# A change to a kernel

A Trainium2 kernel in raw Bass. Each change is traced through the code before it is run; then its result is given, and at the end why.

## The inputs

From the reference program:

~~~python
kernel_name = 'mk_recurrent_d1_jaxref_r2_e43003'
_drawn_inputs = setup_inputs
def setup_inputs(seed: int=0):
    np.random.seed(seed)
    _w = jnp.asarray
    def _L0_attn_setup():
        import jax, jax.numpy as jnp
        import numpy as np
        B, C, L = (64, 256, 2048)
        key = jax.random.key(seed)
        x = jax.random.normal(key, (B, C, L), dtype=jnp.float32)
        return {'x': x}
    _L0_attn_in = _L0_attn_setup()
    def _L0_ffn_setup():
        import jax, jax.numpy as jnp
        import numpy as np
        def sparsemax(z):
            E = z.shape[-1]
            z_sorted = -jnp.sort(-z, axis=-1)
            z_cum = jnp.cumsum(z_sorted, axis=-1)
            k = jnp.arange(1, E + 1, dtype=z.dtype)
            support = 1.0 + k * z_sorted > z_cum
            k_z = jnp.sum(support, axis=-1, keepdims=True)
            tau_sum = jnp.take_along_axis(z_cum, k_z.astype(jnp.int32) - 1, axis=-1)
            tau = (tau_sum - 1.0) / k_z.astype(z.dtype)
            return jnp.maximum(z - tau, 0.0)
        key = jax.random.key(seed)
        ks = jax.random.split(key, 6)
        B, S, D_IN, D_OUT, E, R = (8, 1024, 2048, 2048, 8, 16)
        x = jax.random.normal(ks[0], (B, S, D_IN), dtype=jnp.float32)
        W_base = jax.random.normal(ks[1], (D_OUT, D_IN), dtype=jnp.float32) * D_IN ** (-0.5)
        b_base = jax.random.normal(ks[2], (D_OUT,), dtype=jnp.float32) * 0.01
        W_router = jax.random.normal(ks[3], (E, D_IN), dtype=jnp.float32) * D_IN ** (-0.5)
        b_router = jnp.zeros((E,), dtype=jnp.float32)
        lora_A = jax.random.normal(ks[4], (E, D_IN, R), dtype=jnp.float32) * D_IN ** (-0.5)
        lora_B = jnp.zeros((E, R, D_OUT), dtype=jnp.float32)
        return {'x': x, 'W_base': W_base, 'b_base': b_base, 'W_router': W_router, 'b_router': b_router, 'lora_A': lora_A, 'lora_B': lora_B}
    _L0_ffn_in = _L0_ffn_setup()
    _d = {'L0_attn_x': _L0_attn_in['x'], 'L0_ffn_W_base': _L0_ffn_in['W_base'], 'L0_ffn_b_base': _L0_ffn_in['b_base'], 'L0_ffn_W_router': _L0_ffn_in['W_router'], 'L0_ffn_b_router': _L0_ffn_in['b_router'], 'L0_ffn_lora_A': _L0_ffn_in['lora_A'], 'L0_ffn_lora_B': _L0_ffn_in['lora_B']}
    _x0 = _d['L0_attn_x']
    _d['L0_attn_x'] = jax.random.normal(jax.random.fold_in(jax.random.key(seed), 1), (2, 2048, 2048), dtype=_x0.dtype)
    del _x0
    return _d
def setup_inputs(seed=0):
    import zlib
    import numpy as np
    out = dict(_drawn_inputs(seed))
    spreads = {'L0_ffn_b_router': (0.0, 0.658), 'L0_ffn_lora_B': (0.0, 0.1)}
    factors = {'L0_ffn_b_base': 8.0}
    for name, (base, spread) in spreads.items():
        noise = np.random.default_rng([zlib.crc32(name.encode()), seed]).standard_normal(out[name].shape)
        drawn = base * np.exp(spread * noise) if base else spread * noise
        out[name] = jnp.asarray(drawn.astype(out[name].dtype))
    for name, factor in factors.items():
        out[name] = (out[name] * factor).astype(out[name].dtype)
    return out
~~~

## The kernel

This version passes the check below. Parts that the changes do not touch are left out, as marked.

~~~python
def build(nc, x, W, b_base, Wr, b_router, lora_A, lora_B, out, g_dram):
    from contextlib import ExitStack
    import concourse.bass as bass
    from concourse import mybir
    F32, F16, BF16, U32 = mybir.dt.float32, mybir.dt.float16, mybir.dt.bfloat16, mybir.dt.uint32
    ALU = mybir.AluOpType
    ACT = mybir.ActivationFunctionType
    AX = mybir.AxisListType
    ds = bass.ds
    P = 128
    _, C, L = x.shape
    O = W.shape[0]
    E, _, R = lora_A.shape
    ER = E * R
    KB = L // P
    CH = 512
    NQ = L // CH
    BPQ = CH // P
    HALF = KB // 2
    PAIRS = C // P
    AUG = ER + E
    XS = 2.0 ** 8
    EPS = 1e-5
    AHEAD = 1
    EXP = 1 << 23
    B_PAIRS = 8
    B_STATS = PAIRS // B_PAIRS
    D_STEPS = B_PAIRS
    D_PAIRS = (PAIRS - B_PAIRS) // D_STEPS
    B_TILES = 2 * B_PAIRS
    WT = O // P
    IT_A, IT_R, IT_AT, IT_W = 0, 1, 2, 3
    ITEMS = IT_W + WT
    G_X0 = 0
    G_A = G_X0 + 4
    G_X1 = G_A + 4
    G_AT = G_X1 + 4
    G_W = G_AT + 4
    G_X2 = G_W + 4 * WT
    TB = G_X2 - 4 * 2
    HB = TB - 4
    PX = 8
    xr = x.rearrange("b c l -> (b c) l")
    outr = out.rearrange("b c l -> (b c) l")
    with ExitStack() as ctx:
        def sb(name, shape, dt):
            return ctx.enter_context(nc.sbuf_tensor(name, shape, dt))
        def sem(name):
            return ctx.enter_context(nc.semaphore(name))
        w_hi = sb("w_hi", [P, KB, O], F16)
        w_lo = sb("w_lo", [P, KB, O], F16)
        a_hi = sb("a_hi", [P, KB, AUG], F16)
        a_lo = sb("a_lo", [P, KB, AUG], F16)
        b_lora = sb("b_lora", [ER, O], F32)
        unscale = sb("unscale", [P, O], BF16)
        bias = sb("bias", [P, O], F32)
# ... lines 57 to 60 left out
        xc = sb("xc", [P, 2, CH], F32)
        zs = sb("zs", [P, 2, CH], F32)
        ident = sb("ident", [P, P], F32)
        mean = sb("mean", [P, 2, PAIRS + 1], F32)
        rs = sb("rs", [P, 2, PAIRS + 1], F32)
        rstd = sb("rstd", [P, 2, PAIRS + 1], F32)
        nmr = sb("nmr", [P, 2, PAIRS + 1], F32)
# ... lines 68 to 70 left out
        vare = sb("vare", [P, 2], F32)
        std = sb("std", [P, 2], F32)
        r2 = sb("r2", [P, 2], F32)
        l1 = sb("l1", [P, ITEMS], F32)
        eb = sb("eb", [P, ITEMS], U32)
        sc = sb("sc", [P, ITEMS], U32)
        us = sb("us", [P, ITEMS], U32)
# ... lines 78 to 92 left out
        sp_n = sb("sp_n", [P, 4], F32)
        work = sb("work", [P, 4 * L + 1024], F32)
        stage = [work[:, (2 + k) % 4 * L:((2 + k) % 4 + 1) * L] for k in range(4)]
        a_grouped = bias[:, :]
        diag = [work[:, 4 * L + k * CH:4 * L + (k + 1) * CH] for k in range(2)]
        acc = [work[:, n * L:(n + 1) * L] for n in range(2)]
        xp = [work[:, (2 + n) * L:(3 + n) * L] for n in range(2)]
# ... lines 100 to 106 left out
        zb = [ctx.enter_context(nc.psum_tensor(f"zb{k}", [P, CH], F32)) for k in range(4)]
        tp = [ctx.enter_context(nc.psum_tensor(f"tp{k}", [P, CH], F32)) for k in range(2)]
        hb = ctx.enter_context(nc.psum_tensor("hb", [P, CH], F32))
        hwb = ctx.enter_context(nc.psum_tensor("hwb", [P, CH], F32))
        s_const = sem("s_const")
        s_ident = sem("s_ident")
        s_x0 = sem("s_x0")
        s_item = [sem(f"s_item{k}") for k in range(4)]
        s_ag = sem("s_ag")
        s_l1 = sem("s_l1")
        s_scaled = sem("s_scaled")
        s_at = sem("s_at")
# ... lines 119 to 123 left out
        s_rowu = sem("s_rowu")
        s_var = sem("s_var")
        s_std = sem("s_std")
        s_rstd = sem("s_rstd")
        s_xc = [sem(f"s_xc{k}") for k in range(2)]
        s_xn = sem("s_xn")
        s_tp = sem("s_tp")
# ... lines 131 to 135 left out
        s_hwT = sem("s_hwT")
# ... lines 137 to 139 left out
        s_gst = [sem(f"s_gst{k}") for k in range(2)]
        s_xp = sem("s_xp")
        s_xnp = sem("s_xnp")
        s_acc = sem("s_acc")
# ... lines 144 to 150 left out
        TILES_D = 2 * D_PAIRS
# ... lines 152 to 161 left out
        UNITS = len(units)
# ... lines 163 to 167 left out
        def tile_of(i, t):
            return B_TILES + TILES_D * i + t, B_PAIRS + D_PAIRS * i + t // 2, t % 2
        def next_of(j, n):
            return (j, 1) if n == 0 else (j + 1, 0)
        def rows(n, j):
            return ds(j * P + n * C, P)
        def cols(q):
            return slice(q * CH, (q + 1) * CH)
        def unit_place(i, u):
# ... lines 177 to 181 left out
        block = ctx.enter_context(nc.Block())
        @block.sync
        def _(sp):
            raw0 = [bias[:, :], b_lora[:, :]]
            for n in range(2):
                sp.dma_start(raw0[n], xr[rows(n, 0), :]).then_inc(s_x0, 16)
            sp.dma_start(stage[IT_A].rearrange("p (e v) -> p e v", e=E),
                         lora_A.rearrange("e (p k) r -> p e (k r)", p=P)).then_inc(s_item[IT_A], 16)
            sp.dma_start(stage[IT_R][0:E, :], Wr).then_inc(s_item[IT_R], 16)
            def load_chunk(T, j, n, q, group=None):
                if group is not None:
                    sp.wait_ge(s_tp, group + 1)
                sp.dma_start(xc[:, q % 2, :], xr[rows(n, j), cols(q)]).then_inc(s_xc[q % 2], 16)
            def load_w(m):
                k = (IT_W + m) % 4
                sp.dma_start(stage[k], W[m * P:(m + 1) * P, :]).then_inc(s_item[k], 16)
            load_chunk(0, 0, 0, 0)
            load_chunk(0, 0, 0, 1)
            load_w(0)
            load_chunk(0, 0, 0, 2, G_X0)
            load_chunk(0, 0, 0, 3, G_X0 + 1)
            load_chunk(1, 0, 1, 0, G_X0 + 2)
            load_chunk(1, 0, 1, 1, G_X0 + 3)
            sp.wait_ge(s_ag, 1)
            load_w(1)
            sp.wait_ge(s_rt, 1)
            load_w(2)
            sp.wait_ge(s_var, 1)
            sp.dma_start(b_lora[:, :], lora_B.rearrange("e r o -> (e r) o")).then_inc(s_const, 16)
            sp.dma_start(bias_r[:, :], b_router.rearrange("(a e) -> a e", a=1).to_broadcast([P, E]))\
                .then_inc(s_const, 16)
            sp.wait_ge(s_tp, G_A + 4)
            sp.dma_start(bias[:, :], b_base.rearrange("(a o) -> a o", a=1).to_broadcast([P, O])).then_inc(s_const, 16)
            load_chunk(1, 0, 1, 2, G_X1)
            load_chunk(1, 0, 1, 3, G_X1 + 1)
            load_chunk(2, 1, 0, 0, G_X1 + 2)
            load_chunk(2, 1, 0, 1, G_X1 + 3)
            for m in range(3, WT):
                sp.wait_ge(s_tp, G_AT + 4 * (m - 2))
                load_w(m)
            def load_pair(p, order):
                if not isinstance(order, int) or order > 0:
                    sp.wait_ge(s_acc, AHEAD + order)
                for n in range(2):
                    sp.dma_start(xp[n], xr[rows(n, p), :]).then_inc(s_xp, 16)
            sp.wait_ge(s_tp, G_X2)
            load_pair(1, 0)
            load_chunk(2, 1, 0, 2, G_X2)
            load_chunk(2, 1, 0, 3, G_X2 + 1)
            load_pair(0, 1)
            with sp.Fori(1, B_PAIRS) as i:
                for n in range(2):
                    T = 2 * i + n
# ... lines 235 to 238 left out
            for k in range(2):
                sp.wait_ge(s_gst[k], AHEAD + 16 * B_TILES * 2)
            def load_unit(i, k, ahead=0):
                n, j, q, _ = unit_place(i, units[k])
                b = k % 2
                down = ahead * P
                sp.dma_start(xa[b], xr[down:, :][rows(n, j), cols(q)]).then_inc(s_fl[b], 16)
                sp.dma_start(xo[b], xr[down:, :][rows(1 - n, j), cols(q)]).then_inc(s_fl[b], 16)
                if units[k][0] == "early":
# ... lines 248 to 281 left out
        def _(pool):
            nc.gpsimd.memset(ident[:, :], 0.0).then_inc(s_ident, 1)
            nc.gpsimd.memset(ones[:, :], 1.0).then_inc(s_ident, 1)
            nc.gpsimd.memset(one8[:, :], 1.0).then_inc(s_ident, 1)
            for e in range(E):
                nc.gpsimd.memset(kio[:, e:e + 1], float(e + 1)).then_inc(s_ident, 1)
            for s in (s_hw, s_hwT, s_hwtp, s_z, s_acc, *s_gst, *s_out):
                nc.gpsimd.nop().then_inc(s, AHEAD)
            for tab in (mean, rs):
                nc.gpsimd.memset(tab[:, :, :], 0.0).then_inc(s_ident, 1)
            pool.wait_ge(s_ident, 5 + E)
            nc.gpsimd.affine_select(out=ident[:, :], in_=ident[:, :], compare_op=ALU.not_equal, fill=1.0,
                                    base=0, pattern=[[-1, P]], channel_multiplier=1).then_inc(s_ident, 1)
        IDENT = 6 + E
        def item_dst(w, a, m, q):
            if m >= IT_W:
                return w[:, 4 * q:4 * q + 4, (m - IT_W) * P:(m - IT_W + 1) * P]
            return a[:, 4 * q:4 * q + 4, 0:ER]
        def item_group(m):
            return G_AT if m == IT_AT else G_W + 4 * (m - IT_W)
        def x_group(T):
            return (G_X0, G_X1, G_X2)[T]
        @block.scalar
        def _(act):
            def row_sums(m):
                np_ = E if m == IT_R else P
                if m == IT_AT:
                    act.wait_ge(s_at, 1)
                else:
                    act.wait_ge(s_item[m % 4], 16 * (m // 4 + (m % 4 != IT_AT)))
                if m == IT_AT:
                    spare = a_lo[:, :, 0:ER]
                else:
                    at = (m - IT_W if m >= IT_W else WT - 1) * P
                    spare = w_lo[0:np_, :, at:at + P]
                nc.scalar.activation(spare, stage[m % 4][0:np_, :].rearrange("p (k c) -> p k c", k=KB), ACT.Abs,
                                     accum_out=l1[0:np_, m:m + 1]).then_inc(s_l1, 1)
            def root():
                nc.scalar.activation(std[:, :], vare[:, :], ACT.Sqrt).then_inc(s_std, 1)
            def evacuate(dst, bank, group):
                act.wait_ge(s_tp, group + 1)
                nc.scalar.activation(dst, tp[bank][:, :].rearrange("p (k r) -> p k r", k=4), ACT.Copy)\
                    .then_inc(s_hi, 1)
            def item_hi(m):
                for q in range(4):
                    evacuate(item_dst(w_hi, a_hi, m, q), q % 2, item_group(m) + q)
            def hi_part(n, q, group):
                evacuate(xt_hi[:, n, 4 * q:4 * q + 4, :], q % 2, group)
            def hwT_out(T, n):
                act.wait_ge(s_hwtp, AHEAD + T + 1)
                nc.scalar.activation(hwT[:, n, :], hwb[0:ER, 0:P], ACT.Copy).then_inc(s_hwT, 1)
            def silu(count, b):
                act.wait_ge(s_zb, count + 1)
                nc.scalar.activation(zs[:, b, :], zs[:, b, :], ACT.Silu).then_inc(s_g, 1)
            def store_g(count, b, n, j, q):
                act.wait_ge(s_g, count + 1)
                act.dma_start(g_dram[ds(j * P + n * B_PAIRS * P, P), cols(q)], zs[:, b, :]).then_inc(s_gst[b], 16)
            act.wait_ge(s_var, 1)
            root()
            row_sums(IT_R)
            act.wait_ge(s_rt, 1)
            nc.scalar.activation(a_hi[:, :, ER:AUG], hb[:, 0:P].rearrange("p (k e) -> p k e", e=E), ACT.Copy)\
                .then_inc(s_rhi, 1)
# ... lines 345 to 349 left out
            row_sums(IT_AT)
            item_hi(IT_AT)
            for m in range(IT_W, ITEMS):
                if m + 1 < ITEMS:
                    row_sums(m + 1)
                item_hi(m)
                c, place = divmod(m - IT_W - 4, 4)
                if c == 0 and place < 2:
                    hwT_out(place, place)
                if c >= 1 and place == 0:
                    for n in range(2):
                        silu(2 * (c - 1) + n, n)
                    for n in range(2):
                        store_g(2 * (c - 1) + n, n, n, 0, c - 1)
            def pair_root(order):
                act.wait_ge(s_var, order + 2)
                root()
            def pair_norm(order):
                act.wait_ge(s_rstd, order + 2)
                for n in range(2):
                    nc.scalar.activation(xp[n], xp[n], ACT.Identity, scale=r2[:, n:n + 1],
                                         bias=std[:, n:n + 1]).then_inc(s_xnp, 1)
            for n in range(2):
                silu(4 + n, n)
            for n in range(2):
                store_g(4 + n, n, n, 0, 2)
            pair_root(0)
            pair_norm(0)
            act.wait_ge(s_z, AHEAD + 7)
            for q in range(4):
                hi_part(0, q, G_X2 + q)
            for n in range(2):
                silu(6 + n, n)
            for n in range(2):
                store_g(6 + n, n, n, 0, 3)
            pair_root(1)
            pair_norm(1)
            with act.Fori(1, B_PAIRS) as i:
                for n in range(2):
                    T = 2 * i + n
                    p = B_STATS * i + n
                    def hi(q):
                        hi_part(1 - n, q, TB + 4 * (T + 1) + q)
                    pair_root(p)
                    pair_norm(p)
                    act.wait_ge(s_z, AHEAD + 4 * T)
                    hi(0)
                    hi(1)
# ... lines 398 to 407 left out
                    store_g(4 * T + 3, 1, n, i, 3)
            act.wait_ge(s_d, 1)
            nc.scalar.activation(ex[:, :], ex[:, :], ACT.Exp).then_inc(s_e, 1)
            def norm_unit(i, k):
# ... lines 412 to 435 left out
                    def norms(group):
                        for k in group:
                            norm_unit(i, k)
                    def hi(q):
                        hi_part(1 - n, q, TB + PX + 4 * (T + 1) + q)
# ... lines 441 to 457 left out
        def _(dve):
            v = nc.vector
            def row_stats(src):
                for n in range(2):
                    for q in range(NQ):
                        v.bn_stats(bn[:, n, q, :], src[n][:, cols(q)])
                dve.drain()
                for n in range(2):
                    v.bn_aggr(mv[:, n, :], bn[:, n, :, :])
                dve.drain()
                v.tensor_scalar(vare[:, :], mv[:, :, 1], EPS, None, ALU.add).then_inc(s_var, 1)
            def row_tables(j, count):
                dve.wait_ge(s_std, count)
                v.reciprocal(r2[:, :], std[:, :])
                dve.drain()
                v.scalar_tensor_tensor(out=std[:, :], in0=mv[:, :, 0], scalar=-1.0, in1=r2[:, :],
                                       op0=ALU.mult, op1=ALU.mult)
                v.tensor_copy(mean[:, :, ds(j, 1)].rearrange("p n a -> p (n a)"), mv[:, :, 0])
                v.tensor_scalar(rs[:, :, ds(j, 1)].rearrange("p n a -> p (n a)"), r2[:, :], XS, None, ALU.mult)
                v.tensor_copy(rstd[:, :, ds(j, 1)].rearrange("p n a -> p (n a)"), r2[:, :])
                dve.drain()
                v.tensor_copy(nmr[:, :, ds(j, 1)].rearrange("p n a -> p (n a)"), std[:, :]).then_inc(s_rstd, 1)
            def scale_item(m):
                np_ = E if m == IT_R else P
                one = slice(m, m + 1)
                dve.wait_ge(s_l1, {IT_R: 1, IT_W: 2, IT_AT: 3}.get(m, m))
                v.tensor_scalar(l1[0:np_, one], l1[0:np_, one], 2.0 ** -100, None, ALU.max)
                dve.drain()
                v.tensor_scalar(eb[0:np_, one], l1[0:np_, one].bitcast(U32), 0xFF * EXP, None, ALU.bitwise_and)
                dve.drain()
                v.tensor_scalar(sc[0:np_, one], eb[0:np_, one], -1.0, float((2 * 127 + 14) * EXP), ALU.mult, ALU.add)
                v.tensor_scalar(us[0:np_, one], eb[0:np_, one], float(-(14 + 8) * EXP), None, ALU.add)
                dve.drain()
                v.tensor_scalar(isc[0:np_, one], sc[0:np_, one].bitcast(F32), XS, None, ALU.mult)
                v.tensor_scalar(stage[m % 4][0:np_, :], stage[m % 4][0:np_, :], sc[0:np_, one].bitcast(F32), None,
                                ALU.mult).then_inc(s_scaled, 1)
            def norm_chunk(T, j, n, q):
                dve.wait_ge(s_xc[q % 2], 16 * (2 * T + q // 2 + 1))
                v.tensor_scalar(xc[:, q % 2, :], xc[:, q % 2, :], mean[:, n, ds(j, 1)], rs[:, n, ds(j, 1)],
                                ALU.subtract, ALU.mult).then_inc(s_xn, 1)
            def split(dst, hi, bank, count):
                dve.wait_ge(s_hi, count)
                v.tensor_tensor(dst, tp[bank][:, :].rearrange("p (k r) -> p k r", k=4), hi, ALU.subtract)\
                    .then_inc(s_lo, 1)
            def lo_part(n, q, count):
                split(xt_lo[:, n, 4 * q:4 * q + 4, :], xt_hi[:, n, 4 * q:4 * q + 4, :], q % 2, count)
            def item_lo(m):
                for q in range(4):
                    split(item_dst(w_lo, a_lo, m, q), item_dst(w_hi, a_hi, m, q), q % 2, item_group(m) + q + 1 - 4)
            def build_diag(slot, columns):
                for a, (col, np_) in enumerate(columns):
                    v.tensor_scalar(slot[0:np_, a * P:a * P + np_], ident[0:np_, 0:np_], col, None, ALU.mult)
                dve.drain()
                v.memset(sp_n[:, :], 0.0).then_inc(s_diag, 1)
            def build_rows(c):
                if c:
                    dve.wait_ge(s_row, 2 * c + 1)
                for k, table in enumerate((us[:, :].bitcast(F32), isc[:, :])):
                    build_diag(diag[k], [(table[:, IT_W + 4 * c + a:IT_W + 4 * c + a + 1], P) for a in range(4)])
            def read_rows(c):
                dve.wait_ge(s_row, 2 * c + 2)
                v.tensor_copy(unscale[:, cols(c)], hwb[:, :]).then_inc(s_rowu, 1)
                dve.wait_ge(s_row, 2 * c + 3)
                v.tensor_tensor(b_lora[:, cols(c)], b_lora[:, cols(c)], hb[:, :], ALU.mult).then_inc(s_rowu, 1)
            dve.wait_ge(s_x0, 32)
            row_stats([bias[:, :], b_lora[:, :]])
            dve.wait_ge(s_ident, IDENT)
            row_tables(0, 1)
            dve.drain()
            scale_item(IT_R)
            norm_chunk(0, 0, 0, 0)
            norm_chunk(0, 0, 0, 1)
            dve.wait_ge(s_item[IT_A], 16)
            v.tensor_copy(a_grouped.rearrange("p (k e r) -> p k e r", k=KB, e=E),
                          stage[IT_A].rearrange("p (e k r) -> p k e r", e=E, k=KB)).then_inc(s_ag, 1)
            dve.wait_ge(s_rhi, 1)
            v.tensor_tensor(a_lo[:, :, ER:AUG], hb[:, 0:P].rearrange("p (k e) -> p k e", e=E),
                            a_hi[:, :, ER:AUG], ALU.subtract).then_inc(s_rowu, 1)
            for q in range(4):
                lo_part(0, q, G_X0 + q + 1)
                if q < 2:
                    norm_chunk(0, 0, 0, q + 2)
            norm_chunk(1, 0, 1, 0)
            norm_chunk(1, 0, 1, 1)
            at = stage[IT_AT].rearrange("a (p k) -> a k p", k=KB)
            for q in range(4):
                dve.wait_ge(s_tp, G_A + q + 1)
                v.tensor_copy(at[:, 4 * q:4 * q + 4, :], tp[q % 2][:, :].rearrange("p (k o) -> p k o", k=4))\
                    .then_inc(s_lo, 1)
            dve.drain()
            v.memset(sp_n[:, :], 0.0).then_inc(s_at, 1)
            for q in range(4):
                lo_part(1, q, G_X1 + q + 1 - 4)
                if q < 2:
                    norm_chunk(1, 0, 1, q + 2)
            scale_item(IT_AT)
            scale_item(IT_W)
            dve.drain()
            build_diag(diag[0], [(us[:, IT_AT:IT_AT + 1].bitcast(F32), P), (us[0:E, IT_R:IT_R + 1].bitcast(F32), E)])
            item_lo(IT_AT)
            dve.wait_ge(s_row, 1)
            v.tensor_copy(unscale_aug[:, :], hb[:, 0:AUG]).then_inc(s_rowu, 1)
            dve.drain()
            def mix_h(T):
                dve.wait_ge(s_h, T + 1)
                dve.wait_ge(s_hwtp, AHEAD + T)
                v.tensor_tensor(haug[:, :], hb[:, 0:AUG], unscale_aug[:, :], ALU.mult)
                dve.drain()
                v.tensor_tensor(sp_z[:, :], haug[:, ER:AUG], bias_r[:, :], ALU.add)
                dve.drain()
                v.max(sp_s[:, :], sp_z[:, :])
                dve.drain()
                v.tensor_tensor_scan(sp_c[:, :], one8[:, :], sp_s[:, :], 0.0, ALU.mult, ALU.add)
                v.tensor_tensor(sp_k[:, :], sp_s[:, :], kio[:, :], ALU.mult)
                dve.drain()
                v.scalar_tensor_tensor(out=sp_u[:, :], in0=sp_k[:, :], scalar=1.0, in1=sp_c[:, :],
                                       op0=ALU.add, op1=ALU.is_gt, accum_out=sp_n[:, 0:1])
                dve.drain()
                v.scalar_tensor_tensor(out=sp_v[:, :], in0=sp_s[:, :], scalar=1.0, in1=sp_u[:, :],
                                       op0=ALU.mult, op1=ALU.mult, accum_out=sp_n[:, 1:2])
                v.reciprocal(sp_n[:, 2:3], sp_n[:, 0:1])
                dve.drain()
                v.tensor_scalar(sp_n[:, 3:4], sp_n[:, 1:2], -1.0, sp_n[:, 2:3], ALU.add, ALU.mult)
                dve.drain()
                v.tensor_scalar(sp_w[:, :], sp_z[:, :], sp_n[:, 3:4], 0.0, ALU.subtract, ALU.max)
                dve.drain()
                v.tensor_tensor(hw[:, :].rearrange("p (e r) -> p e r", e=E),
                                haug[:, 0:ER].rearrange("p (e r) -> p e r", e=E),
                                sp_w[:, :].rearrange("p (e a) -> p e a", a=1).to_broadcast([P, E, R]),
                                ALU.mult).then_inc(s_hw, 1)
            def z_out(chunks):
                for count, bank, q, b in chunks:
                    dve.wait_ge(s_z, AHEAD + count + 1)
                    v.tensor_tensor(zs[:, b, :], zb[bank][:, :], unscale[:, cols(q)], ALU.mult).then_inc(s_zused, 1)
                dve.drain()
                for count, bank, q, b in chunks:
                    v.tensor_tensor(zs[:, b, :], zs[:, b, :], bias[:, cols(q)], ALU.add).then_inc(s_zb, 1)
            def first_z_out(c):
                for n in range(2):
                    if c:
                        dve.wait_ge(s_gst[n], AHEAD + 16 * c)
                z_out([(2 * c + n, 2 * (c % 2) + n, c, n) for n in range(2)])
            def g_stored(T, q):
                dve.wait_ge(s_gst[q % 2], AHEAD + 16 * (2 * T + q // 2))
            dve.wait_ge(s_const, 48)
            for m in range(IT_W, ITEMS):
                c, place = divmod(m - IT_W - 4, 4)
                if m + 1 < ITEMS:
                    scale_item(m + 1)
                if place == 2:
                    dve.drain()
                    build_rows(c + 1)
                if c == 0 and place < 2:
                    mix_h(place)
                item_lo(m)
                if c >= 1 and place == 0:
                    first_z_out(c - 1)
                if place == 3:
                    read_rows(c + 1)
            first_z_out(2)
            dve.wait_ge(s_tp, G_X2)
            v.memset(acc[0], 0.0)
            v.memset(acc[1], 0.0)
            dve.drain()
            def pair_stats(p, order):
                dve.wait_ge(s_xp, 32 * order + 32)
                row_stats(xp)
                row_tables(p, order + 2)
            def pair_sums(order, half):
                part = slice(half * 1024, half * 1024 + 1024)
                if half == 0:
                    dve.wait_ge(s_xnp, 2 * order + 2)
                v.tensor_tensor(dtmp, xp[1][:, part], xp[0][:, part], ALU.subtract)
                dve.drain()
                v.tensor_tensor(xp[0][:, part], xp[0][:, part], dtmp, ALU.mult)
                v.tensor_tensor(xp[1][:, part], xp[1][:, part], dtmp, ALU.mult)
                dve.drain()
                v.tensor_tensor(acc[0][:, part], acc[0][:, part], xp[0][:, part], ALU.add)
                last = v.tensor_tensor(acc[1][:, part], acc[1][:, part], xp[1][:, part], ALU.subtract)
                if half == 1:
                    dve.drain()
                    v.memset(sp_v[:, :], 0.0).then_inc(s_acc, 1)
            pair_stats(1, 0)
            dve.drain()
            norm_chunk(2, 1, 0, 0)
            norm_chunk(2, 1, 0, 1)
            pair_sums(0, 0)
            lo_part(0, 0, HB + 4 * 2 + 1)
            norm_chunk(2, 1, 0, 2)
            lo_part(0, 1, HB + 4 * 2 + 2)
            norm_chunk(2, 1, 0, 3)
            pair_sums(0, 1)
            lo_part(0, 2, HB + 4 * 2 + 3)
            lo_part(0, 3, HB + 4 * 2 + 4)
            first_z_out(3)
            pair_stats(0, 1)
            pair_sums(1, 0)
            pair_sums(1, 1)
            with dve.Fori(1, B_PAIRS) as i:
                for n in range(2):
                    T = 2 * i + n
                    nj, nn = next_of(i, n)
                    p = B_STATS * i + n
                    def lo(q):
                        lo_part(nn, q, HB + 4 * (T + 1) + q + 1)
# ... lines 663 to 694 left out
            def p_row(g):
                dve.wait_ge(s_tp, TB + 4 * (B_TILES + 1) + g + 1)
                v.tensor_copy(prow[g // NQ][:, cols(g % NQ)], tp[g % 2][:, :]).then_inc(s_lo, 1)
# ... lines 698 to 734 left out
                    def lo(q):
                        lo_part(nn, q, HB + 4 * (T + 1) + q + 1)
# ... lines 737 to 755 left out
        def _(pe):
            mm = nc.tensor.matmul
            def transpose_group(bank, src, group):
                if not isinstance(group, int) or group >= 2:
                    pe.wait_ge(s_lo, group - 1)
                for a in range(4):
                    last = nc.tensor.transpose(tp[bank][:, a * P:(a + 1) * P], src[:, a * P:(a + 1) * P], ident[:, :])
                last.then_inc(s_tp, 1)
            def transpose_chunk(T, q, group):
                pe.wait_ge(s_xn, 4 * T + q + 1)
                transpose_group(q % 2, xc[:, q % 2, :], group)
            def passes(n, k):
                return ((xt_hi[:, n, k, :], 0), (xt_hi[:, n, k, :], 1), (xt_lo[:, n, k, :], 0))
            def hidden(n):
                for k in range(KB):
                    for a, (lhs, w) in enumerate(passes(n, k)):
                        last = mm(hb[:, 0:AUG], lhs, (a_hi, a_lo)[w][:, k, :], start=(k == 0 and a == 0),
                                  stop=(k == KB - 1 and a == 2))
                last.then_inc(s_h, 1)
            def base(bank, n, c, ks):
                for k in ks:
                    for a, (lhs, w) in enumerate(passes(n, k)):
                        mm(zb[bank][:, :], lhs, (w_hi, w_lo)[w][:, k, cols(c)], start=(k == 0 and a == 0), stop=False)
            def lora(bank, n, c):
                mm(zb[bank][:, :], hwT[:, n, :], b_lora[:, cols(c)], start=False, stop=True).then_inc(s_z, 1)
            def transpose_hw(T):
                pe.wait_ge(s_hw, AHEAD + T + 1)
                pe.wait_ge(s_hwT, AHEAD + T)
                nc.tensor.transpose(hwb[0:ER, 0:P], hw[:, :], ident[:, :]).then_inc(s_hwtp, 1)
            def item_group_pe(m, q):
                if q == 0:
                    pe.wait_ge(s_scaled, 2 if m == IT_AT else m - IT_W + 3)
                transpose_group(q % 2, stage[m % 4][:, 4 * q * P:4 * (q + 1) * P], item_group(m) + q)
            def make_rows(c):
                for k, bank in enumerate((hwb, hb)):
                    pe.wait_ge(s_diag, 2 + 2 * c + k)
                    mm(bank[:, :], ones[:, :], diag[k], start=True, stop=True).then_inc(s_row, 1)
            pe.wait_ge(s_ident, IDENT)
            pe.wait_ge(s_scaled, 1)
            for k in range(KB):
                last = nc.tensor.transpose(hb[:, k * E:(k + 1) * E], stage[IT_R][0:E, k * P:(k + 1) * P],
                                           ident[0:E, 0:E])
            last.then_inc(s_rt, 1)
            for q in range(4):
                transpose_chunk(0, q, G_X0 + q)
            pe.wait_ge(s_ag, 1)
            for q in range(4):
                transpose_group(q % 2, a_grouped[:, 4 * q * P:4 * (q + 1) * P], G_A + q)
            for q in range(4):
                transpose_chunk(1, q, G_X1 + q)
            for q in range(4):
                item_group_pe(IT_AT, q)
            pe.wait_ge(s_diag, 1)
            pe.wait_ge(s_rowu, 1)
            mm(hb[:, 0:ER], ones[:, :], diag[0][:, 0:ER], start=True, stop=True)
            mm(hb[:, ER:AUG], ones[0:E, :], diag[0][0:E, P:P + E], start=True, stop=True).then_inc(s_row, 1)
            for m in range(IT_W, IT_W + 4):
                for q in range(4):
                    item_group_pe(m, q)
            pe.wait_ge(s_rowu, 2)
            make_rows(0)
            pe.wait_ge(s_rowu, 4)
            hidden(0)
            for c in range(NQ - 1):
                banks = [2 * (c % 2) + n for n in range(2)]
                if c == 2:
                    pe.wait_ge(s_zused, 2)
                for place in range(4):
                    for q in range(4):
                        item_group_pe(IT_W + 4 * (c + 1) + place, q)
                        for n in range(2):
                            base(banks[n], n, c, [4 * place + q])
                    if c == 0 and place < 2:
                        transpose_hw(place)
                        if place == 0:
                            hidden(1)
                if c == 0:
                    pe.wait_ge(s_hwT, AHEAD + 2)
                make_rows(c + 1)
                pe.wait_ge(s_rowu, 2 + 2 * (c + 1))
                for n in range(2):
                    lora(banks[n], n, c)
            pe.wait_ge(s_rowu, 2 + 2 * NQ)
            pe.wait_ge(s_zused, 4)
            base(2, 0, 3, range(KB))
            lora(2, 0, 3)
# ... lines 842 to 845 left out
            def tile(T, n, px):
                def next_chunk(q):
                    transpose_chunk(T + 1, q, TB + px + 4 * (T + 1) + q)
                def bank_free(c):
                    pe.wait_ge(s_zused, 4 * T + c - 3)
                pe.wait_ge(s_lo, TB + px + 4 * T + 4)
                pe.wait_ge(s_hw, AHEAD + T)
                hidden(n)
# ... lines 854 to 889 left out
def kernel(L0_attn_x, L0_ffn_W_base, L0_ffn_b_base, L0_ffn_W_router, L0_ffn_b_router, L0_ffn_lora_A, L0_ffn_lora_B):
# ... lines 891 to 900 left out
    args = [nc.dram_tensor(k, a.shape, mybir.dt.from_np(a.dtype), kind="ExternalInput").ap() for k, a in ins.items()]
    shape = ins["in_x"].shape
    out = nc.dram_tensor("out_0", shape, mybir.dt.float32, kind="ExternalOutput").ap()
    g_dram = nc.dram_tensor("g_early", (shape[1], shape[2]), mybir.dt.float32, kind="Internal").ap()
# ... lines 905 to 908 left out
~~~

## The check

Each version is built for the chip and then run in the instruction-level simulator with its race detector on. The run must end, and the outputs must be finite and agree with the reference within bounds. A version can fail by a data race, a semaphore race, a deadlock, NaN or inf, wrong values, a read of memory that it has not written, or a refusal by the build. The simulator fills memory that was never written with NaN and refuses most reads of bytes that still belong to an earlier tile.

## Change 1, to the kernel above

~~~diff
--- before.py
+++ after.py
@@ -71,7 +71,7 @@
         vare = sb("vare", [P, 2], F32)
         std = sb("std", [P, 2], F32)
         r2 = sb("r2", [P, 2], F32)
-        l1 = sb("l1", [P, ITEMS], F32)
+        l1 = sb("l1", [P, 2, ITEMS], F32)
         eb = sb("eb", [P, ITEMS], U32)
         sc = sb("sc", [P, ITEMS], U32)
         us = sb("us", [P, ITEMS], U32)
@@ -93,7 +93,7 @@
         sp_n = sb("sp_n", [P, 4], F32)
         work = sb("work", [P, 4 * L + 1024], F32)
         stage = [work[:, (2 + k) % 4 * L:((2 + k) % 4 + 1) * L] for k in range(4)]
-        a_grouped = bias[:, :]
+        a_grouped, *raw0 = [w_hi[:, 2 * k:2 * k + 2, :].rearrange("p k o -> p (k o)").bitcast(F32) for k in range(3)]
         diag = [work[:, 4 * L + k * CH:4 * L + (k + 1) * CH] for k in range(2)]
         acc = [work[:, n * L:(n + 1) * L] for n in range(2)]
         xp = [work[:, (2 + n) * L:(3 + n) * L] for n in range(2)]
@@ -109,6 +109,7 @@
         hb = ctx.enter_context(nc.psum_tensor("hb", [P, CH], F32))
         hwb = ctx.enter_context(nc.psum_tensor("hwb", [P, CH], F32))
         s_const = sem("s_const")
+        s_bias = sem("s_bias")
         s_ident = sem("s_ident")
         s_x0 = sem("s_x0")
         s_item = [sem(f"s_item{k}") for k in range(4)]
@@ -182,7 +183,6 @@
         block = ctx.enter_context(nc.Block())
         @block.sync
         def _(sp):
-            raw0 = [bias[:, :], b_lora[:, :]]
             for n in range(2):
                 sp.dma_start(raw0[n], xr[rows(n, 0), :]).then_inc(s_x0, 16)
             sp.dma_start(stage[IT_A].rearrange("p (e v) -> p e v", e=E),
@@ -195,37 +195,29 @@
             def load_w(m):
                 k = (IT_W + m) % 4
                 sp.dma_start(stage[k], W[m * P:(m + 1) * P, :]).then_inc(s_item[k], 16)
-            load_chunk(0, 0, 0, 0)
-            load_chunk(0, 0, 0, 1)
             load_w(0)
-            load_chunk(0, 0, 0, 2, G_X0)
-            load_chunk(0, 0, 0, 3, G_X0 + 1)
-            load_chunk(1, 0, 1, 0, G_X0 + 2)
-            load_chunk(1, 0, 1, 1, G_X0 + 3)
             sp.wait_ge(s_ag, 1)
             load_w(1)
             sp.wait_ge(s_rt, 1)
             load_w(2)
-            sp.wait_ge(s_var, 1)
             sp.dma_start(b_lora[:, :], lora_B.rearrange("e r o -> (e r) o")).then_inc(s_const, 16)
             sp.dma_start(bias_r[:, :], b_router.rearrange("(a e) -> a e", a=1).to_broadcast([P, E]))\
                 .then_inc(s_const, 16)
-            sp.wait_ge(s_tp, G_A + 4)
-            sp.dma_start(bias[:, :], b_base.rearrange("(a o) -> a o", a=1).to_broadcast([P, O])).then_inc(s_const, 16)
-            load_chunk(1, 0, 1, 2, G_X1)
-            load_chunk(1, 0, 1, 3, G_X1 + 1)
-            load_chunk(2, 1, 0, 0, G_X1 + 2)
-            load_chunk(2, 1, 0, 1, G_X1 + 3)
             for m in range(3, WT):
                 sp.wait_ge(s_tp, G_AT + 4 * (m - 2))
                 load_w(m)
+                if m == 4:
+                    sp.dma_start(bias[:, :], b_base.rearrange("(a o) -> a o", a=1).to_broadcast([P, O]))\
+                        .then_inc(s_bias, 16)
+                    for q in range(2):
+                        load_chunk(2, 1, 0, q)
             def load_pair(p, order):
-                if not isinstance(order, int) or order > 0:
-                    sp.wait_ge(s_acc, AHEAD + order)
+                sp.wait_ge(s_acc, AHEAD + order)
                 for n in range(2):
                     sp.dma_start(xp[n], xr[rows(n, p), :]).then_inc(s_xp, 16)
-            sp.wait_ge(s_tp, G_X2)
-            load_pair(1, 0)
+            for n in range(2):
+                sp.wait_ge(s_tp, G_X2 - 4 * (2 - n))
+                sp.dma_start(xp[n], xr[rows(n, 1), :]).then_inc(s_xp, 16)
             load_chunk(2, 1, 0, 2, G_X2)
             load_chunk(2, 1, 0, 3, G_X2 + 1)
             load_pair(0, 1)
@@ -303,19 +295,22 @@
             return (G_X0, G_X1, G_X2)[T]
         @block.scalar
         def _(act):
-            def row_sums(m):
+            def row_sums(m, halves=(0, 1)):
                 np_ = E if m == IT_R else P
-                if m == IT_AT:
-                    act.wait_ge(s_at, 1)
-                else:
-                    act.wait_ge(s_item[m % 4], 16 * (m // 4 + (m % 4 != IT_AT)))
-                if m == IT_AT:
-                    spare = a_lo[:, :, 0:ER]
-                else:
-                    at = (m - IT_W if m >= IT_W else WT - 1) * P
-                    spare = w_lo[0:np_, :, at:at + P]
-                nc.scalar.activation(spare, stage[m % 4][0:np_, :].rearrange("p (k c) -> p k c", k=KB), ACT.Abs,
-                                     accum_out=l1[0:np_, m:m + 1]).then_inc(s_l1, 1)
+                if 0 in halves:
+                    if m == IT_AT:
+                        act.wait_ge(s_at, 1)
+                    else:
+                        act.wait_ge(s_item[m % 4], 16 * (m // 4 + (m % 4 != IT_AT)))
+                for h in halves:
+                    part = slice(h * HALF, (h + 1) * HALF)
+                    if m == IT_AT:
+                        spare = a_lo[:, part, 0:ER]
+                    else:
+                        at = (m - IT_W if m >= IT_W else WT - 1) * P
+                        spare = w_lo[0:np_, part, at:at + P]
+                    nc.scalar.activation(spare, stage[m % 4][0:np_, :].rearrange("p (k c) -> p k c", k=KB)[:, part, :],
+                                         ACT.Abs, accum_out=l1[0:np_, h, m:m + 1]).then_inc(s_l1, 1)
             def root():
                 nc.scalar.activation(std[:, :], vare[:, :], ACT.Sqrt).then_inc(s_std, 1)
             def evacuate(dst, bank, group):
@@ -325,6 +320,8 @@
             def item_hi(m):
                 for q in range(4):
                     evacuate(item_dst(w_hi, a_hi, m, q), q % 2, item_group(m) + q)
+                    if q % 2 == 1 and m + 2 < ITEMS:
+                        row_sums(m + 2, (q // 2,))
             def hi_part(n, q, group):
                 evacuate(xt_hi[:, n, 4 * q:4 * q + 4, :], q % 2, group)
             def hwT_out(T, n):
@@ -350,40 +347,34 @@
             row_sums(IT_AT)
             item_hi(IT_AT)
             for m in range(IT_W, ITEMS):
-                if m + 1 < ITEMS:
-                    row_sums(m + 1)
                 item_hi(m)
                 c, place = divmod(m - IT_W - 4, 4)
                 if c == 0 and place < 2:
                     hwT_out(place, place)
-                if c >= 1 and place == 0:
-                    for n in range(2):
-                        silu(2 * (c - 1) + n, n)
-                    for n in range(2):
-                        store_g(2 * (c - 1) + n, n, n, 0, c - 1)
-            def pair_root(order):
-                act.wait_ge(s_var, order + 2)
+                if c >= 1 and place < 2:
+                    silu(2 * (c - 1) + place, place)
+                    store_g(2 * (c - 1) + place, place, place, 0, c - 1)
+            def pair_root(p):
+                act.wait_ge(s_var, p + 1)
                 root()
-            def pair_norm(order):
-                act.wait_ge(s_rstd, order + 2)
+            def pair_norm(order, scale=r2, offset=std):
                 for n in range(2):
-                    nc.scalar.activation(xp[n], xp[n], ACT.Identity, scale=r2[:, n:n + 1],
-                                         bias=std[:, n:n + 1]).then_inc(s_xnp, 1)
+                    nc.scalar.activation(xp[n], xp[n], ACT.Identity, scale=scale[:, n:n + 1],
+                                         bias=offset[:, n:n + 1]).then_inc(s_xnp, 1)
+            pair_root(1)
             for n in range(2):
                 silu(4 + n, n)
-            for n in range(2):
                 store_g(4 + n, n, n, 0, 2)
-            pair_root(0)
+            act.wait_ge(s_rstd, 2)
             pair_norm(0)
             act.wait_ge(s_z, AHEAD + 7)
             for q in range(4):
                 hi_part(0, q, G_X2 + q)
             for n in range(2):
                 silu(6 + n, n)
-            for n in range(2):
                 store_g(6 + n, n, n, 0, 3)
-            pair_root(1)
-            pair_norm(1)
+            act.wait_ge(s_xp, 64)
+            pair_norm(1, rstd[:, :, 0], nmr[:, :, 0])
             with act.Fori(1, B_PAIRS) as i:
                 for n in range(2):
                     T = 2 * i + n
@@ -391,6 +382,7 @@
                     def hi(q):
                         hi_part(1 - n, q, TB + 4 * (T + 1) + q)
                     pair_root(p)
+                    act.wait_ge(s_rstd, p + 1)
                     pair_norm(p)
                     act.wait_ge(s_z, AHEAD + 4 * T)
                     hi(0)
@@ -477,22 +469,31 @@
                 v.tensor_copy(rstd[:, :, ds(j, 1)].rearrange("p n a -> p (n a)"), r2[:, :])
                 dve.drain()
                 v.tensor_copy(nmr[:, :, ds(j, 1)].rearrange("p n a -> p (n a)"), std[:, :]).then_inc(s_rstd, 1)
-            def scale_item(m):
+            def scale_of(m):
                 np_ = E if m == IT_R else P
                 one = slice(m, m + 1)
-                dve.wait_ge(s_l1, {IT_R: 1, IT_W: 2, IT_AT: 3}.get(m, m))
-                v.tensor_scalar(l1[0:np_, one], l1[0:np_, one], 2.0 ** -100, None, ALU.max)
-                dve.drain()
-                v.tensor_scalar(eb[0:np_, one], l1[0:np_, one].bitcast(U32), 0xFF * EXP, None, ALU.bitwise_and)
+                dve.wait_ge(s_l1, 2 * {IT_R: 1, IT_W: 2, IT_AT: 3}.get(m, m))
+                v.tensor_scalar(l1[0:np_, 0, one], l1[0:np_, 0, one], l1[0:np_, 1, one], 2.0 ** -100, ALU.add, ALU.max)
+                dve.drain()
+                v.tensor_scalar(eb[0:np_, one], l1[0:np_, 0, one].bitcast(U32), 0xFF * EXP, None, ALU.bitwise_and)
                 dve.drain()
                 v.tensor_scalar(sc[0:np_, one], eb[0:np_, one], -1.0, float((2 * 127 + 14) * EXP), ALU.mult, ALU.add)
                 v.tensor_scalar(us[0:np_, one], eb[0:np_, one], float(-(14 + 8) * EXP), None, ALU.add)
                 dve.drain()
                 v.tensor_scalar(isc[0:np_, one], sc[0:np_, one].bitcast(F32), XS, None, ALU.mult)
-                v.tensor_scalar(stage[m % 4][0:np_, :], stage[m % 4][0:np_, :], sc[0:np_, one].bitcast(F32), None,
-                                ALU.mult).then_inc(s_scaled, 1)
+            def scale_half(m, h):
+                np_ = E if m == IT_R else P
+                half = stage[m % 4][0:np_, h * L // 2:(h + 1) * L // 2]
+                v.tensor_scalar(half, half, sc[0:np_, m:m + 1].bitcast(F32), None, ALU.mult).then_inc(s_scaled, 1)
+            def scale_item(m):
+                scale_of(m)
+                scale_half(m, 0)
+                scale_half(m, 1)
+            def norm_raw(n, q):
+                v.tensor_scalar(xc[:, q % 2, :], raw0[n][:, cols(q)], mean[:, n, 0:1], rs[:, n, 0:1],
+                                ALU.subtract, ALU.mult).then_inc(s_xn, 1)
             def norm_chunk(T, j, n, q):
-                dve.wait_ge(s_xc[q % 2], 16 * (2 * T + q // 2 + 1))
+                dve.wait_ge(s_xc[q % 2], 16 * (2 * (T - 2) + q // 2 + 1))
                 v.tensor_scalar(xc[:, q % 2, :], xc[:, q % 2, :], mean[:, n, ds(j, 1)], rs[:, n, ds(j, 1)],
                                 ALU.subtract, ALU.mult).then_inc(s_xn, 1)
             def split(dst, hi, bank, count):
@@ -501,9 +502,14 @@
                     .then_inc(s_lo, 1)
             def lo_part(n, q, count):
                 split(xt_lo[:, n, 4 * q:4 * q + 4, :], xt_hi[:, n, 4 * q:4 * q + 4, :], q % 2, count)
-            def item_lo(m):
+            def item_lo(m, between):
                 for q in range(4):
                     split(item_dst(w_lo, a_lo, m, q), item_dst(w_hi, a_hi, m, q), q % 2, item_group(m) + q + 1 - 4)
+                    if q < 3 and m + 1 < ITEMS:
+                        scale_of(m + 1) if q == 0 else scale_half(m + 1, q - 1)
+                    for slot, work_, *args in between:
+                        if slot == q:
+                            work_(*args)
             def build_diag(slot, columns):
                 for a, (col, np_) in enumerate(columns):
                     v.tensor_scalar(slot[0:np_, a * P:a * P + np_], ident[0:np_, 0:np_], col, None, ALU.mult)
@@ -520,13 +526,13 @@
                 dve.wait_ge(s_row, 2 * c + 3)
                 v.tensor_tensor(b_lora[:, cols(c)], b_lora[:, cols(c)], hb[:, :], ALU.mult).then_inc(s_rowu, 1)
             dve.wait_ge(s_x0, 32)
-            row_stats([bias[:, :], b_lora[:, :]])
+            row_stats(raw0)
             dve.wait_ge(s_ident, IDENT)
             row_tables(0, 1)
             dve.drain()
             scale_item(IT_R)
-            norm_chunk(0, 0, 0, 0)
-            norm_chunk(0, 0, 0, 1)
+            norm_raw(0, 0)
+            norm_raw(0, 1)
             dve.wait_ge(s_item[IT_A], 16)
             v.tensor_copy(a_grouped.rearrange("p (k e r) -> p k e r", k=KB, e=E),
                           stage[IT_A].rearrange("p (e k r) -> p k e r", e=E, k=KB)).then_inc(s_ag, 1)
@@ -536,9 +542,9 @@
             for q in range(4):
                 lo_part(0, q, G_X0 + q + 1)
                 if q < 2:
-                    norm_chunk(0, 0, 0, q + 2)
-            norm_chunk(1, 0, 1, 0)
-            norm_chunk(1, 0, 1, 1)
+                    norm_raw(0, q + 2)
+            norm_raw(1, 0)
+            norm_raw(1, 1)
             at = stage[IT_AT].rearrange("a (p k) -> a k p", k=KB)
             for q in range(4):
                 dve.wait_ge(s_tp, G_A + q + 1)
@@ -549,12 +555,11 @@
             for q in range(4):
                 lo_part(1, q, G_X1 + q + 1 - 4)
                 if q < 2:
-                    norm_chunk(1, 0, 1, q + 2)
+                    norm_raw(1, q + 2)
             scale_item(IT_AT)
-            scale_item(IT_W)
             dve.drain()
             build_diag(diag[0], [(us[:, IT_AT:IT_AT + 1].bitcast(F32), P), (us[0:E, IT_R:IT_R + 1].bitcast(F32), E)])
-            item_lo(IT_AT)
+            item_lo(IT_AT, [])
             dve.wait_ge(s_row, 1)
             v.tensor_copy(unscale_aug[:, :], hb[:, 0:AUG]).then_inc(s_rowu, 1)
             dve.drain()
@@ -592,37 +597,31 @@
                 dve.drain()
                 for count, bank, q, b in chunks:
                     v.tensor_tensor(zs[:, b, :], zs[:, b, :], bias[:, cols(q)], ALU.add).then_inc(s_zb, 1)
-            def first_z_out(c):
-                for n in range(2):
-                    if c:
-                        dve.wait_ge(s_gst[n], AHEAD + 16 * c)
-                z_out([(2 * c + n, 2 * (c % 2) + n, c, n) for n in range(2)])
+            def first_z_out(c, n):
+                if c == 0 and n == 0:
+                    dve.wait_ge(s_bias, 16)
+                if c:
+                    dve.wait_ge(s_gst[n], AHEAD + 16 * c)
+                z_out([(2 * c + n, 2 * (c % 2) + n, c, n)])
             def g_stored(T, q):
                 dve.wait_ge(s_gst[q % 2], AHEAD + 16 * (2 * T + q // 2))
-            dve.wait_ge(s_const, 48)
+            dve.wait_ge(s_const, 32)
             for m in range(IT_W, ITEMS):
                 c, place = divmod(m - IT_W - 4, 4)
-                if m + 1 < ITEMS:
-                    scale_item(m + 1)
+                between = []
+                if c == 0 and place < 2:
+                    between.append((1, mix_h, place))
+                if c >= 1 and place < 2:
+                    between.append((1, first_z_out, c - 1, place))
                 if place == 2:
-                    dve.drain()
-                    build_rows(c + 1)
-                if c == 0 and place < 2:
-                    mix_h(place)
-                item_lo(m)
-                if c >= 1 and place == 0:
-                    first_z_out(c - 1)
+                    between.append((3, build_rows, c + 1))
                 if place == 3:
-                    read_rows(c + 1)
-            first_z_out(2)
-            dve.wait_ge(s_tp, G_X2)
-            v.memset(acc[0], 0.0)
-            v.memset(acc[1], 0.0)
-            dve.drain()
+                    between.append((3, read_rows, c + 1))
+                item_lo(m, between)
             def pair_stats(p, order):
                 dve.wait_ge(s_xp, 32 * order + 32)
                 row_stats(xp)
-                row_tables(p, order + 2)
+                row_tables(p, p + 1)
             def pair_sums(order, half):
                 part = slice(half * 1024, half * 1024 + 1024)
                 if half == 0:
@@ -641,6 +640,12 @@
             dve.drain()
             norm_chunk(2, 1, 0, 0)
             norm_chunk(2, 1, 0, 1)
+            first_z_out(2, 0)
+            first_z_out(2, 1)
+            dve.wait_ge(s_tp, G_X2)
+            v.memset(acc[0], 0.0)
+            v.memset(acc[1], 0.0)
+            dve.drain()
             pair_sums(0, 0)
             lo_part(0, 0, HB + 4 * 2 + 1)
             norm_chunk(2, 1, 0, 2)
@@ -649,8 +654,8 @@
             pair_sums(0, 1)
             lo_part(0, 2, HB + 4 * 2 + 3)
             lo_part(0, 3, HB + 4 * 2 + 4)
-            first_z_out(3)
-            pair_stats(0, 1)
+            first_z_out(3, 0)
+            first_z_out(3, 1)
             pair_sums(1, 0)
             pair_sums(1, 1)
             with dve.Fori(1, B_PAIRS) as i:
@@ -784,14 +789,14 @@
                 nc.tensor.transpose(hwb[0:ER, 0:P], hw[:, :], ident[:, :]).then_inc(s_hwtp, 1)
             def item_group_pe(m, q):
                 if q == 0:
-                    pe.wait_ge(s_scaled, 2 if m == IT_AT else m - IT_W + 3)
+                    pe.wait_ge(s_scaled, 4 if m == IT_AT else 2 * (m - IT_W + 3))
                 transpose_group(q % 2, stage[m % 4][:, 4 * q * P:4 * (q + 1) * P], item_group(m) + q)
             def make_rows(c):
                 for k, bank in enumerate((hwb, hb)):
                     pe.wait_ge(s_diag, 2 + 2 * c + k)
                     mm(bank[:, :], ones[:, :], diag[k], start=True, stop=True).then_inc(s_row, 1)
             pe.wait_ge(s_ident, IDENT)
-            pe.wait_ge(s_scaled, 1)
+            pe.wait_ge(s_scaled, 2)
             for k in range(KB):
                 last = nc.tensor.transpose(hb[:, k * E:(k + 1) * E], stage[IT_R][0:E, k * P:(k + 1) * P],
                                            ident[0:E, 0:E])
@@ -825,14 +830,14 @@
                         item_group_pe(IT_W + 4 * (c + 1) + place, q)
                         for n in range(2):
                             base(banks[n], n, c, [4 * place + q])
+                        if place == 3 and q == 1:
+                            if c == 0:
+                                pe.wait_ge(s_hwT, AHEAD + 2)
+                            make_rows(c + 1)
                     if c == 0 and place < 2:
                         transpose_hw(place)
                         if place == 0:
                             hidden(1)
-                if c == 0:
-                    pe.wait_ge(s_hwT, AHEAD + 2)
-                make_rows(c + 1)
-                pe.wait_ge(s_rowu, 2 + 2 * (c + 1))
                 for n in range(2):
                     lora(banks[n], n, c)
             pe.wait_ge(s_rowu, 2 + 2 * NQ)
~~~

### Trace

1. Hunks in order.
- `l1` becomes `[P, 2, ITEMS]`. `a_grouped` and `raw0` become F32 views of `w_hi` rows 0-1, 2-3 and 4-5. `s_bias` is new.
- SP: the chunk loads for T=0 and T=1 go. `bias` and two `xc` loads move behind `load_w(4)`. `xp` loads wait on `s_tp`.
- ACT: `row_sums` works in halves and moves into `item_hi`. SiLU, stores and pair roots are reordered, and pair 0 is normalized from `rstd`/`nmr`.
- DVE: `scale_item` is split. `norm_raw` is new, and `item_lo` takes `between`. `first_z_out` is per n, and pair 0's second statistics go.
- PE: `s_scaled` counts double, `make_rows` moves to place 3, q 1, and a `s_rowu` wait goes.

2. Views. O = 2048, so two F16 rows hold 8192 bytes, which is 2048 F32. The slices are disjoint, and the starred assignment leaves two entries in `raw0`. Does ACT overwrite `w_hi` before the last `norm_raw` or the transposes of `a_grouped`? The first writer is `item_hi(IT_W)`, which waits `s_tp >= G_W + 1`. The PE reaches that group only after G_A and G_X1, and `transpose_chunk(1, 3, ...)` waited `s_xn >= 8`. Matmuls complete in program order, as the Trainium skill's TensorE page says, so every read precedes.

3. `xc` without its DMA. `norm_raw(0, 2)` writes `xc[0]` after `lo_part(0, 0)`. That waits `s_hi >= 1`, whose ACT producer waited `s_tp >= 1`. `norm_raw(1, 2)` follows `lo_part(1, 0)`, with `s_hi >= G_X1 + 1 - 4`; the A groups give no `s_hi`, so the count fits. The tables are drained after `row_tables(0, 1)`. T=2 loads come after `s_tp >= G_AT + 8`, past G_X1. `norm_chunk` waits 16 for q 0 and 32 for q 2, which agrees with one and two loads per semaphore.

4. Row sums. ACT's sequence gives `s_l1` 2 (IT_R), 4 (IT_W, in unprinted lines but implied by the map), 6 (IT_AT), then 8 for item 4. `scale_of(4)` waits 8 and item 18 waits 36. The sum for m+2 waits for its stage load: W index j+2 needs index j-2 transposed, before item j. Item 4 waits `s_item[0] >= 32`, item 5 `s_item[1] >= 32`, item 6 `s_item[2] >= 16`, all reached. The spare in `w_lo` belongs to item m+2, and DVE writes there only after `scale_of(m+2)` waited. ADD with a `[P,1]` pointer and MAX with an immediate is an ordinary `tensor_scalar`.

5. Scaling counts. IT_R gives 2, IT_AT 4, W item 0 gives 6 and W item 15 gives 36; PE waits `2 * (m - IT_W + 3)`, hence 6 and 36. `scale_half` reads `sc`, which a drain separates from its write.

6. `build_rows` lost its preceding `dve.drain()`. Is `isc` of item m+1 read stale? `isc` is the last write of `scale_of`, undrained. `build_rows` first builds from `us`, written before a drain, and `build_diag` drains before the second table, `isc`, is read. The hazard the Trainium skill describes for same-engine reads is therefore covered.

7. PE/DVE loop, c = 0. Item 4: splits q 0 and 1 run, then `mix_h(0)` needs `s_h >= 1`, given by `hidden(0)` earlier. PE q 2 and 3 need only splits 0 and 1. `transpose_hw(0)` then waits `s_hw`, which `mix_h(0)` supplies. `hidden(1)` reuses `hb` after that. Item 5's `mix_h(1)` waits `s_h >= 2` and `s_hwtp >= AHEAD + 1`, both behind it. ACT gives `hwT_out(1)` after `item_hi` of W item 5. At place 3, q 1, `make_rows(1)` waits `s_hwT >= AHEAD + 2` and `s_diag >= 4, 5`; `build_rows(1)` is at place 2, slot 3, whose groups PE already issued. No cycle. That `build_rows` follows `mix_h(1)` on DVE, so `hb` is free.

8. Removed `pe.wait_ge(s_rowu, 2 + 2 * (c + 1))`. Can `lora` for c = 1 read `b_lora` columns before `read_rows(1)` finishes? `read_rows(1)` runs at W item 7, slot 3. PE for c = 1 waits on `s_scaled` of W item 9. That increment is in `item_lo` of W item 8, behind the drains of `scale_of`, hence after the multiply. For c = 2, `read_rows(2)` at item 11 is covered by the wait for item 13. For c = 0 `pe.wait_ge(s_rowu, 4)` stands before `hidden(0)`. `make_rows(2)` overwrites `hwb`/`hb` after `s_diag` from `build_rows(2)`, later than `read_rows(1)`. Closed.

9. `base` for c = 1 starts beside item 8. Group g waits `s_lo >= g - 1`, so only the split just before may be missing, q 3 of item 7. At place 0, k is 0 to 3, which is q 0 data; k 12 to 15 come at place 3. Banks: c = 2 waits `s_zused >= 2`, from `first_z_out(0, 0)` and `(0, 1)` at items 8 and 9.

10. `z` and stores. `first_z_out(0, 0)` waits `s_bias >= 16`; SP issued that after `load_w(4)`. `first_z_out(1, n)` waits one store, issued by ACT after W items 8 and 9; `(2, n)` waits two, after items 12 and 13. `s_const` now carries two DMAs, and the printed wait is 32.

11. `xp`. `stage[0]` is `xp[0]`. Its last item is W 13, complete at `s_tp >= G_X2 - 8`; `stage[1]`, W 14, completes at `G_X2 - 4`. Each load waits exactly that. `acc` regions hold W 15 and W 12, and the memsets still wait `s_tp >= G_X2`.

12. Pair order. DVE `pair_stats(1, 0)` waits `s_std >= 2`; ACT's `pair_root(1)` waits `s_var >= 2` and now stands before the SiLU of 4, which depends on `first_z_out(2, 0)` later on DVE. Would the opposite order deadlock? It would, but root comes first. `pair_sums(0, 0)` then waits `s_xnp >= 2`, after ACT's SiLU 4 and 5, both already fed.

13. Pair 0 again. SP reloads `xp` after `s_acc >= AHEAD + 1`, and ACT waits `s_xp >= 64`. `rstd[:, :, 0]` and `nmr[:, :, 0]` come from `row_tables(0, 1)`, and `s_rstd >= 2` was waited. `rows(n, 0)` is the same pair as `raw0`. In the loop p starts at 2: `s_var >= 3`, `s_rstd >= 3`, and `row_tables(p, p + 1)` waits `s_std >= 3`, all consistent with one fewer statistics pass. The loop's calls and later uses of these semaphores are left out and not guessed.

14. `r2` and `std` after `pair_norm(0)`: the next DVE write is pair 2, whose load needs `s_acc >= AHEAD + 2`, after ACT's second norm. The tail `lo_part(0, 0)` waits for ACT's high part, which waits `s_z >= AHEAD + 7`, so `xt` is no longer read for n = 0.

15. Space: `l1` grows by 76 bytes per partition; the total cannot be formed because allocations are left out.

16. Weighing: no printed line shows a race, cycle or wrong count. The riskiest new access is `lora` reading `b_lora` without its `s_rowu` wait; the drains in `scale_of` ahead of the `s_scaled` increment close it. The forecast is a pass, with doubt over unprinted counts.

Verdict before the run: it passes the check (chance of passing: 77 in 100).

### Result

The version passed the check.

## Why change 1 passed

A near version deadlocked:

~~~text
DeadlockException: Deadlock detected!
simulate(): machine quiescent with 43 timeline(s) still parked — deadlock:
  core 0 I-1600: parked on SemWait { wait: SyncWait { sync_type: semaphore, id: 125, ant_name: Some("s_hi"), wait_mode: sem_ge_imm, wait_value: Some(49), wait_reg: None }, receive_overhead_ns: 7 }
  core 0 I-3233: parked on SemWait { wait: SyncWait { sync_type: semaphore, id: 126, ant_name: Some("s_lo"), wait_mode: sem_ge_imm, wait_value: Some(53), wait_reg: None }, receive_overhead_ns: 29 }
~~~

From that version to this one:

~~~diff
--- before.py
+++ after.py
@@ -352,9 +352,7 @@
                 if c == 0 and place < 2:
                     hwT_out(place, place)
-                if c >= 1 and place == 0:
-                    for n in range(2):
-                        silu(2 * (c - 1) + n, n)
-                    for n in range(2):
-                        store_g(2 * (c - 1) + n, n, n, 0, c - 1)
+                if c >= 1 and place < 2:
+                    silu(2 * (c - 1) + place, place)
+                    store_g(2 * (c - 1) + place, place, place, 0, c - 1)
             def pair_root(p):
                 act.wait_ge(s_var, p + 1)
~~~

The easiest place to break was the order of SiLU on ACT against `first_z_out` on DVE, now split per `n`. DVE runs `first_z_out(0, 0)` in W item 8 and `first_z_out(0, 1)` in W item 9, each at slot 1.

The near version kept `if c >= 1 and place == 0:` with both `silu` calls. After `item_hi` of W item 8, ACT therefore reached `silu(1, 1)`, which waits `s_zb >= 2`. The second increment comes from `first_z_out(0, 1)`, behind the q 0 and q 1 splits of W item 9. Those splits need ACT's `item_hi` of W item 9, queued behind the SiLU.

The message fits. With G_W = 16, the q 0 split of W item 9 waits `s_hi` 16 + 36 + 1 - 4 = 49. The q 2 transpose, group 54, waits `s_lo` 53. Both values are printed as parked; ACT's own wait is not among the printed lines, so that link is read from the code.

In this version `if c >= 1 and place < 2:` with `silu(2 * (c - 1) + place, place)` puts `silu(1, 1)` after `item_hi` of W item 9, so DVE can reach its producer. The rule comes from the code: an in-order queue must not wait on work that needs its own later instruction. The Trainium skill gives strict FIFO for ScalarE and VectorE.

On a chip. No chip run of this version is shown, and a pass in the simulator leaves that open.

The trace in hindsight. The forecast was right. Step 10 comes nearest to the deciding place: it puts the stores after W items 8 and 9 and sets them against `first_z_out`. It does not trace the cycle from SiLU through `s_zb` and `s_hi` back to ACT; step 12 makes that kind of test only for `pair_root(1)`, so the main risk was closed only in part.

Step 14 rests partly on the loop's load, which is left out; step 13 leaves the rest of the loop open, and step 15 forms no space total. The pass settles these for the simulator: the loop's counts agree with one fewer statistics pass, the allocations fit, and the removed `s_rowu` wait of step 8 leaves no race that the detector reports.

To carry over. When a producer on one in-order engine is split into parts and moved between the steps of a loop, check that each consumer wait on the other engine stands after the instructions that the producer's own part needs from it. Follow each such wait round both queues with real counts.
